# A change to a kernel

A Trainium2 kernel in raw Bass. Each change is traced through the code before it is run; then its result is given, and at the end why.

## The inputs

From the reference program:

~~~python
kernel_name = 'mk_adj_resnorm_d2_adj_64_948a06'
~~~

The reference program's inputs, by name, type and shape:

~~~text
x: float32 [128, 128, 64]
adj: float32 [128, 128, 128]
L0_gnn_W1: float32 [128, 192]
L0_gnn_b1: float32 [192]
L0_gnn_W2: float32 [192, 64]
L0_gnn_b2: float32 [64]
L1_gnn_W1: float32 [64, 64]
L1_gnn_b1: float32 [64]
L1_gnn_W2: float32 [64, 64]
L1_gnn_b2: float32 [64]
L1_gnn_W_ih: float32 [192, 64]
L1_gnn_b_ih: float32 [192]
L1_gnn_W_hh: float32 [192, 64]
L1_gnn_b_hh: float32 [192]
~~~

## The kernel

This version passes the check below. Parts that the changes do not touch are left out, as marked.

~~~python
from contextlib import ExitStack
import numpy as np
import concourse.bass as bass
from concourse import mybir
F32 = mybir.dt.float32
BF16 = mybir.dt.bfloat16
F16 = mybir.dt.float16
I32 = mybir.dt.int32
I16 = mybir.dt.int16
U16 = mybir.dt.uint16
F8 = mybir.dt.float8e5
ALU = mybir.AluOpType
ACT = mybir.ActivationFunctionType
AX = mybir.AxisListType
NB = 128
N = 128
F = 64
H = 192
GB = 8
NG = NB // GB
PG = GB // 2
NQ = NB // 4
HALF = 64
C0 = 9
C1 = 6
# ... lines 26 to 31 stand in the diff
B1_MOST = 128.0
WU_MOST = 32768.0
WG_MOST = 32768.0
NA = 4
RD = 5
CI = 0
CTR = CI + 128
CTX = CTR + 128
CTI = CTX + 128
CIO = CTI + 128
CTH = CIO + 64
CSL = CTH + NTH
CML = CSL + 3
CMR = CML + 128
CC0 = CMR + 256
CC1 = CC0 + 64
NC = CC1 + 64
ORDER = (
    ("psp23", "pd", "et", "te", "", "t", "r", "pedp", "r", "et", "erpe", "p", "ed4", "p", "re", "d", "p", "wpre0", "c1"),
    ("s2pd", "3pp", "", "t", "d", "tpp", "", "4teptn", "", "cdp", "d", "pl", "d", "wnd", "dd0p", "", "epdr", "", "d1p"),
)
LAST = (
    ("23st", "dt", "e", "tt", "de", "dnw", "d", "nd", "", "d", "d", "ndn", "d4d0", "nd", "d", "", "d1n", "", "n"),
# ... lines 55 to 61 stand in the diff
    "br bb da db dc dd dw dg dT0 dT1 dT2 dT3 dN0 dN1 dW0 dW1 dW2 dV0 dV1 dV2 out"
).split()
DENSE = (
    "nd mk sm gx gu gn ua st o0 xg m1 m2 msg gate yt "
    "stc xr sqx sqy xgc m1c m2c msc sig tanh "
    "hn in gt y lnx lny powx powy gd h dA dT0 dX0 out"
).split()
def constants():
    c = np.zeros((128, NC), np.float32)
    i = np.arange(128)
    before = i[:, None] <= i[None, :]
    c[:, CI:CI + 128] = np.eye(128)
    c[:, CTR:CTR + 128] = (before & (i[:, None] // HALF == i[None, :] // HALF)) + 128 * np.eye(128)
    c[:, CTX:CTX + 128] = np.eye(128, k=1) - np.eye(128)
    c[:, CTI:CTI + 128] = before
    c[:, CIO:CIO + 64] = np.arange(64)[None, :]
    c[:, CTH:CTH + NTH] = (C0 + C1 * np.arange(NTH))[None, :]
    c[:, CSL:CSL + 3] = i[:, None] == np.arange(3)[None, :]
    c[0, CML:CML + 128] = -C1
    c[1, CML:CML + 128] = -(C0 + 128)
    c[0, CMR:CMR + 256] = np.arange(256) % NV_MAX
    c[1, CMR:CMR + 256] = 1
    c[0:64, CC0:CC0 + 64] = np.eye(64) - 1 / 64
    c[64:128, CC1:CC1 + 64] = np.eye(64) - 1 / 64
    return c
def unit(u):
    g = min(u, NG - 1)
    c = slice(0, GB) if u < NG - 1 else slice(PG * (u - g), PG * (u - g) + PG)
    return g, c, slice(c.start * F, c.stop * F), g
def late(u):
    return u >= NG - 1
def gate(u):
    return [4 * u + k for k in ((1, 2, 3, 4) if u < NG else (2, 4, 1, 3))]
class Lane:
    def __init__(self, engine):
        self.engine = engine
        self.met = {}
    def wait_ge(self, sem, value):
        if value > self.met.get(sem.name, 0):
            self.engine.wait_ge(sem, value)
            self.met[sem.name] = value
class Banks:
    def __init__(self):
        self.gates = {6: [], 7: []}
        self.held = []
        self.turn = 0
    def spare(self, n=1):
        while len(self.held) > 2 - n:
            yield
    def take(self, n=1):
        b = min(x for x in (6, 7) if x not in self.held)
        if n == 1 and self.turn % 2 and not self.held:
            b = 7
# ... lines 115 to 124 stand in the diff
            stages[stage](*args)
    order(do)
DW = 7
GRAPH = (0, 2, 1, 3)
DG = 2 * (2 + 12 + 1)
def build(nc, adj, adjt, xt, xn, w1, w1bt, b1, w2, b2, w1g, b1g, w2g, b2g, wih, bih, whh, bhh, cst, out):
    ctx = ExitStack()
    with ctx:
        def sb(name, shape, dt=F32):
            return ctx.enter_context(nc.sbuf_tensor(name, shape, dt))
        main = {n: ctx.enter_context(nc.semaphore(n)) for n in MAIN}
        dense = {**main, **{n: ctx.enter_context(nc.semaphore("g_" + n)) for n in DENSE}}
        cs = sb("cs", [128, NC])
# ... lines 138 to 161 left out
        bp = sb("bp", [128, 3, H + F], BF16)
        be = sb("be", [128, H + F])
        br = sb("br", [128, H], BF16)
        br2 = sb("br2", [128, GB, F], BF16)
# ... lines 166 to 172 left out
        gbs = sb("gbs", [128, 3])
        HH = sb("HH", [128, 4, 128], F16)
        HL = sb("HL", [128, 4, 128], F16)
        XGh = sb("XGh", [128, 512], F16)
        XGl = sb("XGl", [128, 512], F16)
        AT = [sb(f"AT{i}", [128, GB, 128]) for i in range(NA)]
        XN = [sb(f"XN{i}", [128, GB, F]) for i in range(2)]
        XHL = [sb(f"XHL{i}", [128, GB, 2, F], F16) for i in range(2)]
# ... lines 181 to 187 stand in the diff
        DEG = sb("DEG", [128, GB])
        VE = sb("VE", [128, NB, 2])
        S2 = sb("S2", [128, NG])
        SQ = sb("SQ", [128, GB, F], BF16)
        SY = sb("SY", [128, GB, F], BF16)
        JK = sb("JK", [128, GB * F], BF16)
        SI = [sb(f"SI{i}", [128, GB, 2, 64], BF16) for i in range(2)]
        OV = [sb(f"OV{i}", [128, GB, 2, 64], BF16) for i in range(2)]
        AM = [sb(f"AM{i}", [128, 1280], I16) for i in range(2)]
        WM = [sb(f"WM{i}", [128, 1280], U16) for i in range(2)]
# ... lines 198 to 208 left out
        XR = [sb(f"XR{i}", [128, GB, F]) for i in range(2)]
        X1 = sb("X1", [128, GB, F])
        st = sb("st", [128, 5, GB])
        XG = [sb(f"XG{i}", [128, PG, 128]) for i in range(2)]
        M1 = sb("M1", [128, PG, 128])
        M2 = sb("M2", [128, GB, F])
# ... lines 215 to 223 left out
        Y = sb("Y", [128, GB, F])
        YO = sb("YO", [128, GB, F])
        PS = ctx.enter_context(nc.psum_tensor("PS", [128, 8, 512], F32))
# ... lines 227 to 230 left out
        ident = cs[:, CI:CI + 128]
# ... lines 232 to 239 left out
        def layer1_steps(do, bank, u):
# ... lines 241 to 251 left out
            for k, (name, sem) in enumerate((("xg", "xgc"), ("m1", "m1c"), ("m2", "m2c"), ("msg", "msc"))):
# ... lines 253 to 255 left out
                bank.give(here[0], sem, u + 1)
# ... lines 257 to 275 left out
            if u < NG:
# ... lines 277 to 282 left out
                step("gt", *here)
                if late(u):
                    bank.give(here[0], "gt", 2 * u + 1)
# ... lines 286 to 289 left out
                if not late(u):
                    bank.give(here[0], "in", u + 1)
                yield
                step("gt_in", *here)
                if late(u):
                    bank.give(here[0], "gt", 2 * u + 2)
# ... lines 296 to 307 left out
            if not late(u):
                step("y", *here)
                bank.give(here[0], "y", u + 1)
# ... lines 311 to 319 left out
            if late(u):
                bank.give(here[0], "lny", 2 * u + 2)
# ... lines 322 to 326 left out
        def main_order(do):
            bank = Banks()
            def ranks(g):
                do("mask", g)
                yield
                for q in (2 * g, 2 * g + 1):
                    yield from bank.spare()
                    here = bank.take()
                    do("rank_n", q, *here)
                    bank.give(here[0], "q8", q + 1)
                    yield
                do("split_x", g)
                yield
                do("count", g)
                yield
# ... lines 342 to 348 stand in the diff
                do("rank_t", q, *here)
                bank.give(here[0], "am", q + 1)
                yield
                yield from bank.spare()
                here = bank.take()
                do("rank_ov", q, *here)
                bank.give(here[0], "ao", q + 1)
                yield
                do("words", q)
                yield
            def turns(q):
                for k in range(2):
                    yield from bank.spare()
                    here = bank.take()
                    do("x_turn", q, k, *here)
                    bank.give(here[0], "xe", 2 * q + k + 1)
                    yield
            def prep(q):
                yield from bank.spare()
                here = bank.take()
                do("ov", q, *here)
                bank.give(here[0], "ov", q + 1)
                yield
                if q:
                    yield from table(q)
                    yield from turns(q)
                    for k in range(2):
# ... lines 376 to 379 left out
                        do("v_low", q, k, *here)
                        bank.give(here[0], "vl", 2 * q + k + 1)
                        yield
                else:
# ... lines 384 to 390 left out
                    for k in range(2):
                        do("v_low", q, k, *both[k])
                        bank.give(both[k][0], "vl", 2 * q + k + 1)
# ... lines 394 to 397 left out
                do("surplus", q, *here)
                bank.give(here[0], "nnc", q + 1)
                yield
            def tail(q):
                yield from bank.spare()
                here = bank.take()
                do("s_ov", q, *here)
                bank.give(here[0], "so", q + 1)
# ... lines 406 to 583 left out
        def tensor_main(e):
            pe, s = Lane(e), main
            def rank_n(q, b, gates):
                g, c = q // 2, 4 * (q % 2)
                pe.wait_ge(s["cb"], 1)
                pe.wait_ge(s["mask"], g + 1)
# ... lines 590 to 594 left out
            def off(g, b, gates):
                pe.wait_ge(s["nv"], g + 1)
                for name, v in gates:
                    pe.wait_ge(s[name], v)
                e.matmul(PS[:, b, 0:2 * GB], tri[:], NV[:].rearrange("p b k -> p (b k)"), start=True, stop=True).then_inc(s["off"], 1)
            def ov(q, b, gates):
                g, c = q // 2, 4 * (q % 2)
                pe.wait_ge(s["ss"], g + 1)
                for name, v in gates:
                    pe.wait_ge(s[name], v)
                e.matmul(PS[:, b, :], shf[:], SI[g % 2][:, c:c + 4, :, :].rearrange("p b k n -> p (b k n)"), start=True,
                         stop=True).then_inc(s["od"], 1)
            def rank_t(q, b, gates):
                g, c = q // 2, 4 * (q % 2)
                for name, v in gates:
                    pe.wait_ge(s[name], v)
                e.matmul(PS[:, b, :], trt[:], MT[g % 3][:, c:c + 4, :], start=True, stop=True).then_inc(s["rt"], 1)
            def rank_ov(q, b, gates):
                g, c = q // 2, 4 * (q % 2)
                pe.wait_ge(s["ov"], q + 1)
                for name, v in gates:
                    pe.wait_ge(s[name], v)
                e.matmul(PS[:, b, 0:256], mlr[:, 0:128], mlr[:, 128:384], start=True, stop=False)
                for i in range(4):
                    for h in range(2):
                        k = slice(64 * h, 64 * h + 64)
                        o = PS[k, b, 64 * i:64 * i + 64]
                        e.matmul(o, Q8[g % 2][:, c + i, k], OV[g % 2][:, c + i, h, :], start=False, stop=False)
                        e.matmul(o, N12[g % 2][:, c + i, h:h + 1].to_broadcast([128, 64]), SI[g % 2][:, c + i, h, :],
                                 start=False, stop=(i == 3))
# ... lines 625 to 628 left out
                last.then_inc(s["gov"], 1)
            def x_turn(q, k, b, gates):
                g, c = q // 2, 4 * (q % 2) + 2 * k
                pe.wait_ge(s["xl"], g + 1)
                pe.wait_ge(s["ov"], q + 1)
# ... lines 634 to 642 left out
            def v(q, k, b, gates):
                pe.wait_ge(s["ones"], 1)
                pe.wait_ge(s["br"], 1)
                pe.wait_ge(s["wv"], 1)
# ... lines 647 to 649 left out
                e.matmul(PS[:, b, :].rearrange("p (j n) -> p j n", j=2)[:, :, 0:H], on1[:], br[:].unsqueeze(1).to_broadcast([128, 2, H]),
# ... lines 651 to 657 left out
            def v_low(q, k, b, gates):
                pe.wait_ge(s["vh"], 2 * q + k + 1)
                pe.wait_ge(s["cb"], 1)
                e.matmul(PS[:, b, :].rearrange("p (j n) -> p j n", j=2)[:, :, 0:H], nid[:], VN[q % 2][:, 0, 2 * k:2 * k + 2, :],
                         start=False, stop=True, skip_group_check=True).then_inc(s["vm"], 1)
            def surplus(q, b, gates):
                g, c = q // 2, 4 * (q % 2)
                pe.wait_ge(s["nvc"], 2 * g + 2)
# ... lines 666 to 669 left out
                for i in range(4):
                    m = c + GRAPH[i]
                    last = e.matmul(PS[:, b, 128 * i:128 * i + 128], NVC[g % 2][:, m:m + 1].to_broadcast([128, 128]),
                                    idb[:], start=False, stop=(i == 3))
                last.then_inc(s["nn"], 1)
            def seeds(q):
                b, x = 3 * (q % 2), XE[q % 4]
                pe.wait_ge(s["sy"], 9 * (q - 1))
# ... lines 678 to 711 left out
            def round_a(q, n):
# ... lines 713 to 715 left out
                if n > 1:
                    pe.wait_ge(s["sx"], 9 * q + n - 1)
                wide(q, VA[q % 3], d, cols)
                paired(q, VA[q % 3], d, cols).then_inc(s["gx"], 1)
            def round_b(q, n):
                d, cols = steps(q + 1, 1, n)
                if n == 1:
                    pe.wait_ge(s["sw"], q + 1)
                    pe.wait_ge(s["sx"], 9 * q + 9)
                    wide(q, VA[q % 3], SW[:], nat)
                    paired(q, VA[q % 3], SW[:], nat)
                else:
                    pe.wait_ge(s["sy"], 9 * q + n - 1)
                paired(q, VB[q % 3], d, cols)
                wide(q, VB[q % 3], d, cols).then_inc(s["gy"], 1)
            def s_ov(q, b, gates):
                ac = AC[q % 3]
                pe.wait_ge(s["wv"], 2)
                pe.wait_ge(s["sy"], 9 * q + C1)
# ... lines 735 to 744 left out
            def out0_a(q, b, gates):
                ac = AC[q % 3]
                pe.wait_ge(s["sy"], 9 * q + 9)
# ... lines 748 to 763 left out
            def out0_c(q, b, gates):
# ... lines 765 to 769 left out
            def fsum(b, gates):
                pe.wait_ge(s["flag"], 2)
# ... lines 772 to 775 left out
                last.then_inc(s["fsum"], 1)
# ... lines 777 to 821 left out
        def vector_layer1(e, ve, s):
            def squares1(u, h):
                g, c, w, p = unit(u)
                if late(u) and h == 0:
                    ve.wait_ge(s["xr"], 2 * g + c.stop // 4)
                    ve.wait_ge(s["xg"], p)
                    ve.wait_ge(s["powx"], 2 * p)
                    e.tensor_tensor(X1[:, c, :], XR[g % 2][:, c, :], XR[g % 2][:, c, :], ALU.mult).then_inc(s["sqx"], 1)
                    ve.wait_ge(s["sqx"], 2 * u + 1)
                    e.tensor_reduce(st[:, 0, c], X1[:, c, :], AX.X, ALU.add).then_inc(s["sqx"], 1)
            def scale1(u, h):
                g, c, w, p = unit(u)
                if late(u) and h == 0:
                    ve.wait_ge(s["powx"], 2 * u + 2)
                    e.tensor_tensor(X1[:, c, :], XR[g % 2][:, c, :], st[:, 1, c].unsqueeze(2).to_broadcast([128, PG, F]),
                                    ALU.mult).then_inc(s["lnx"], 2)
            def gt(u, b, gates):
                g, c, w, p = unit(u)
                if late(u):
# ... lines 841 to 843 left out
                    e.scalar_tensor_tensor(GT[:, w], PS[:, b, w], gbs[:, 2:3], GR[:, w], ALU.add, ALU.mult).then_inc(s["gt"], 1)
            def gt_in(u, b, gates):
                g, c, w, p = unit(u)
                if late(u):
                    ve.wait_ge(s["gate"], gate(u)[3])
                    ve.wait_ge(s["gt"], 2 * u + 1)
                    e.tensor_tensor(GT[:, w], PS[:, b, w], GT[:, w], ALU.add).then_inc(s["gt"], 1)
            def gd(u):
                g, c, w, p = unit(u)
                if late(u):
# ... lines 854 to 857 left out
                    e.tensor_tensor(GT[:, w], GT[:, w], GZ[:, w], ALU.mult).then_inc(s["gd"], 1)
            def h(u):
                g, c, w, p = unit(u)
                if late(u):
                    ve.wait_ge(s["gd"], 3 * u + 2)
                    e.tensor_tensor(GT[:, w], GT[:, w], GN[:, w], ALU.add).then_inc(s["gd"], 1)
                    ve.wait_ge(s["gd"], 3 * u + 3)
                    e.tensor_tensor(GT[:, w], GT[:, w], XGf[u % 2][:, w], ALU.add).then_inc(s["h"], 1)
            def squares2(u, h, b, gates):
                g, c, w, p = unit(u)
                if late(u) and h == 0:
                    ve.wait_ge(s["sqy"], 2 * u + 1)
                    ve.wait_ge(s["powy"], 2 * p)
                    e.tensor_reduce(st[:, 2, c], YO[:, c, :], AX.X, ALU.add).then_inc(s["sqy"], 1)
            def scale2(u, h, b, gates):
                g, c, w, p = unit(u)
                if late(u) and h == 0:
                    ve.wait_ge(s["powy"], 2 * u + 2)
                    e.tensor_tensor(YO[:, c, :], PS[:, b, w].rearrange("p (b n) -> p b n", n=F),
                                    st[:, 3, c].unsqueeze(2).to_broadcast([128, PG, F]), ALU.mult).then_inc(s["lny"], 2)
            return {"squares1": squares1, "scale1": scale1, "gt": gt, "gt_in": gt_in, "gd": gd, "h": h, "squares2": squares2,
                    "scale2": scale2}
        def vector_main(e):
            ve, s = Lane(e), main
            def consts():
                ve.wait_ge(s["dc"], 16)
                e.tensor_copy(idb[:], cs[:, CI:CI + 128])
                e.tensor_scalar(nid[:], cs[:, CI:CI + 128], -1.0, None, ALU.mult)
                e.tensor_copy(trt[:], cs[:, CTR:CTR + 128])
                e.tensor_copy(shf[:], cs[:, CTX:CTX + 128])
                e.tensor_copy(tri[:], cs[:, CTI:CTI + 128])
                e.tensor_copy(iot[:], cs[:, CIO:CIO + 64])
                e.tensor_copy(mlr[:], cs[:, CML:CML + 384])
                e.tensor_tensor(CC[:], cs[:, CC0:CC0 + 64], cs[:, CC1:CC1 + 64], ALU.add)
                e.tensor_copy(BDC[:, 0:64], cs[:, CC0:CC0 + 64])
                e.tensor_copy(BDC[:, 64:128], cs[:, CC1:CC1 + 64]).then_inc(s["cb"], 1)
            def mask(g):
                ve.wait_ge(s[f"dT{g % NA}"], 16 * (g // NA + 1))
# ... lines 896 to 932 stand in the diff
                ve.wait_ge(s["ms"], 1)
                ve.wait_ge(s[f"dW{(q - 2) % 3}"], 64 * ((q - 2) // 3 + 1) if q > 1 else 0)
                e.tensor_tensor(WM[q % 2][:], c7[:], AM[q % 2][:].bitcast(U16), ALU.logical_shift_left).then_inc(s["wm"], 1)
            def dgen(t, m):
                last = m + 5
                ve.wait_ge(s[f"dW{t % 3}"], 64 * (t // 3 + 1) if t < NQ else 0)
# ... lines 939 to 948 left out
            def switch(q):
                ve.wait_ge(s[f"dW{q % 3}"], 64 * (q // 3 + 1))
                ve.wait_ge(s["gy"], 9 * (q - 1) + 1)
                e.tensor_scalar(SW[:].rearrange("p i n -> p (i n)"), CW[q % 3][:, 0, second], 28.0, 2.0, ALU.is_equal,
                                ALU.mult).then_inc(s["sw"], 1)
            def round_a(q, n):
# ... lines 955 to 959 left out
                else:
                    ve.wait_ge(s["sx"], 9 * q + n - 1)
                cols = front if n <= C1 else nat
                dst = tiles(ac[:])[:, :, cols]
                e.scalar_tensor_tensor(dst, tiles(PS[:, b:b + 3, :])[:, :, cols], 0.0, dst, ALU.max, ALU.add).then_inc(s["sx"], 1)
            def round_b(q, n):
                b = 3 * (q % 2)
                ve.wait_ge(s["gy"], 9 * q + n)
                if n == 1:
                    ve.wait_ge(s["sx"], 9 * q + 9)
                else:
                    ve.wait_ge(s["sy"], 9 * q + n - 1)
                cols = back if n <= C1 else nat
                dst = tiles(AC[q % 3][:])[:, :, cols]
                e.scalar_tensor_tensor(dst, tiles(PS[:, b:b + 3, :])[:, :, cols], 0.0, dst, ALU.max,
                                       ALU.add).then_inc(s["sy"], 1)
            def wide_w():
                ve.wait_ge(s["da"], 16 * 4)
                e.tensor_scalar(wuv[:, 1, :], wa[:, 1, :], 0.5 * SCALE, None, ALU.mult)
                e.tensor_tensor(wus[:], wa[:, 0, :], wa[:, 1, :], ALU.add).then_inc(s["bp"], 1)
                ve.wait_ge(s["bp"], 1)
                e.tensor_scalar(wuv[:, 0, :], wus[:], SCALE, None, ALU.mult)
                e.tensor_scalar(wus[:], wus[:], SCALE, None, ALU.mult).then_inc(s["bp"], 1)
                e.tensor_copy(wxh[:, 1, :], wuv[:, 1, :])
                ve.wait_ge(s["bp"], 2)
                e.tensor_copy(wxh[:, 0, :], wus[:]).then_inc(s["bp"], 1)
                ve.wait_ge(s["bp"], 3)
                e.tensor_tensor(wxl[:, 1, :], wuv[:, 1, :], wxh[:, 1, :], ALU.subtract)
                e.tensor_tensor(wxl[:, 0, :], wus[:], wxh[:, 0, :], ALU.subtract).then_inc(s["wv"], 1)
                ve.wait_ge(s["bb"], 6)
                ve.wait_ge(s["ms"], 1)
                for k in range(3):
                    r = slice(32 * k, 32 * k + 1)
                    e.tensor_copy(br[r], bp[r, k, 0:H])
                    last = e.tensor_copy(br2[r], bp[r, k, H:H + F].unsqueeze(1).to_broadcast([1, GB, F]))
                last.then_inc(s["br"], 1)
            def fold():
                ve.wait_ge(s["dw"], 16 * DW)
                ve.wait_ge(s["ms"], 1)
                e.tensor_reduce(wst[:, 0:3], w2r[:], AX.X, ALU.add)
                e.tensor_reduce(wst[:, 3:4], b2r[:], AX.X, ALU.add).then_inc(s["bp"], 1)
                ve.wait_ge(s["bp"], 4)
                e.scalar_tensor_tensor(w2c[:], wst[:, 0:3].unsqueeze(2).to_broadcast([128, 3, F]), -1.0 / F, w2r[:],
                                       ALU.mult, ALU.add)
                e.scalar_tensor_tensor(b2c[:], wst[:, 3:4].to_broadcast([128, F]), -1.0 / F, b2r[:], ALU.mult,
                                       ALU.add).then_inc(s["bp"], 1)
                ve.wait_ge(s["bp"], 5)
                e.tensor_scalar(w2s[:], w2c[:], 1.0 / SCALE, None, ALU.mult)
                e.tensor_copy(b2x[:, 0, :], b2c[:]).then_inc(s["bp"], 1)
                for k in range(2):
                    ve.wait_ge(s["bp"], 6 + 2 * k)
                    e.tensor_tensor(b2t[:], b2t[:] if k else b2c[:], b2x[:, k, :], ALU.subtract).then_inc(s["bp"], 1)
                    ve.wait_ge(s["bp"], 7 + 2 * k)
                    e.tensor_copy(b2x[:, k + 1, :], b2t[:]).then_inc(s["bp" if k == 0 else "wv"], 1)
            def bias():
                ve.wait_ge(s["dg"], 16 * DG)
                e.tensor_tensor(gbs[:, 0:2], gb[:, 0:2], gb[:, 3:5], ALU.add)
                e.tensor_scalar(gbs[:, 2:3], gb[:, 5:6], SCALE, None, ALU.mult)
                for t in (BD1, BI, BH):
                    last = e.tensor_scalar(t[:], t[:], SCALE, None, ALU.mult)
                last.then_inc(s["gbs"], 1)
                ve.wait_ge(s["gbs"], 1)
                e.tensor_copy(HH[:, 0, :], BD1[:])
                e.tensor_copy(HH[:, 1:4, :], BH[:]).then_inc(s["bhl"], 1)
                ve.wait_ge(s["bhl"], 1)
                e.tensor_tensor(HL[:, 0, :], BD1[:], HH[:, 0, :], ALU.subtract)
                e.tensor_tensor(HL[:, 1:4, :], BH[:], HH[:, 1:4, :], ALU.subtract).then_inc(s["bhl"], 1)
# ... lines 1027 to 1033 stand in the diff
                e.tensor_reduce(ft[:, 3:4], wst[:, 4:6], AX.X, ALU.max)
                e.tensor_reduce(ft[:, 4:5], wst[:, 4:6], AX.X, ALU.min)
                e.tensor_reduce(ft[:, 6:7], wus[:], AX.X, ALU.max, apply_absolute_value=True)
                ve.wait_ge(s["gbs"], 1)
                e.tensor_reduce(ft[:, 7:8], BD1[:], AX.X, ALU.max, apply_absolute_value=True)
                e.tensor_reduce(ft[:, 8:9], BH[:].rearrange("p k n -> p (k n)"), AX.X, ALU.max, apply_absolute_value=True)
                e.tensor_reduce(ft[:, 5:6], bs[:, 0:H], AX.X, ALU.max, apply_absolute_value=True).then_inc(s["flag"], 1)
                ve.wait_ge(s["flag"], 1)
                for k, (bound, op) in enumerate(((NV_MAX + 0.5, ALU.is_gt), (S2_MOST, ALU.is_gt), (S2_LEAST, ALU.is_lt),
                                                 (CN_MOST, ALU.is_gt),
                                                 (CN_LEAST, ALU.is_lt), (B1_MOST, ALU.is_gt), (WU_MOST, ALU.is_gt),
                                                 (WG_MOST, ALU.is_gt), (WG_MOST, ALU.is_gt))):
                    last = e.tensor_scalar(fb[:, k:k + 1], ft[:, k:k + 1], bound, None, op)
                last.then_inc(s["flag"], 1)
# ... lines 1048 to 1054 stand in the diff
        def vector_dense(e):
            ve, s = Lane(e), dense
            def mask(g):
                ve.wait_ge(s["dA"], 16)
                e.tensor_scalar(AT[1][:], AT[1][:], 0.0, None, ALU.is_gt).then_inc(s["mk"], 1)
                ve.wait_ge(s["mk"], 1)
                e.tensor_reduce(DEG[:], AT[1][:], AX.X, ALU.add).then_inc(s["nd"], 1)
            def source(p, m):
# ... lines 1063 to 1070 left out
                e.scalar_tensor_tensor(t, src, -2.0, AC[0][:, a:a + 1, 0:H].to_broadcast([128, 4, H]), ALU.mult,
                                       ALU.add).then_inc(s["sm"], 1)
                ve.wait_ge(s["sm"], 4 * m + 1)
                e.scalar_tensor_tensor(t, t, 0.0, AT[1][:, 2 * p + a, 4 * r:4 * r + 4].unsqueeze(2).to_broadcast([128, 4, H]),
                                       ALU.max, ALU.mult).then_inc(s["sm"], 1)
                ve.wait_ge(s["sm"], 4 * m + 2)
                e.tensor_reduce(part, t.rearrange("p d n -> p n d"), AX.X, ALU.add).then_inc(s["sm"], 1)
# ... lines 1078 to 1081 left out
                else:
                    e.tensor_tensor(total, total, part, ALU.add).then_inc(s["sm"], 1)
            def out0(p, b, gates):
                ve.wait_ge(s["o0"], p + 1)
                ve.wait_ge(s["nd"], 1)
                for c in range(2):
                    k = 2 * p + c
                    last = e.scalar_tensor_tensor(XR[0][:, k, :], b2c[:], DEG[:, k:k + 1], PS[:, b, 64 * c:64 * c + 64],
                                                  ALU.mult, ALU.add)
                last.then_inc(s["gx"], 1)
            follow(dense_order, {"mask": mask, "source": source, "out0": out0})
        def scalar_layer1(e, ac, s, parts):
            def squares1(u, h):
                if late(u):
                    return
                ac.wait_ge(s["xr"], parts * (u + 1))
# ... lines 1098 to 1101 left out
            def scale1(u, h):
# ... lines 1103 to 1106 left out
                for k in range(4 * h, 4 * h + 4):
                    last = e.activation(X1[:, k, :], XR[u % 2][:, k, :], ACT.Copy, scale=st[:, 1, k:k + 1])
                last.then_inc(s["lnx"], 1)
            def xg(u, b, gates):
# ... lines 1111 to 1116 left out
                e.activation(XGf[u % 2][:, w], PS[:, b, w], ACT.Copy).then_inc(s["xgc"], 1)
            def m1(u, b, gates):
                g, c, w, p = unit(u)
                ac.wait_ge(s["m1"], u + 1)
                ac.wait_ge(s["gt"], 2 * p)
                ac.wait_ge(s["gbs"], 1)
# ... lines 1123 to 1131 left out
            def gate_i(u, k, b, gates):
                g, c, w, p = unit(u)
                ac.wait_ge(s["gate"], gate(u)[k])
                ac.wait_ge(s["gbs"], 1)
                dst = GZ if k else GR
                e.activation(dst[:, w], PS[:, b, w], ACT.Sigmoid, bias=gbs[:, k:k + 1], scale=1.0 / SCALE).then_inc(s["sig"], 1)
            def gate_hn(u, b, gates):
# ... lines 1139 to 1142 left out
                e.activation(GT[:], PS[:, b, :], ACT.Identity, bias=gbs[:, 2:3]).then_inc(s["hn"], 1)
            def gate_in(u, b, gates):
# ... lines 1145 to 1148 left out
                e.activation(M1f, PS[:, b, :], ACT.Copy).then_inc(s["in"], 1)
            def tanh(u):
                g, c, w, p = unit(u)
                ac.wait_ge(s["gt"], 2 * u + 2)
                e.activation(GN[:, w], GT[:, w], ACT.Tanh, bias=gb[:, 2:3], scale=1.0 / SCALE).then_inc(s["tanh"], 1)
            def y(u, b, gates):
                ac.wait_ge(s["yt"], 2 * u + 2)
                ac.wait_ge(s["lny"], 2 * u)
                e.activation(Y[:].rearrange("p b n -> p (b n)"), PS[:, b, :], ACT.Copy).then_inc(s["y"], 1)
# ... lines 1158 to 1170 left out
            def scale2(u, h, b, gates):
# ... lines 1172 to 1175 left out
                for k in range(4 * h, 4 * h + 4):
                    last = e.activation(YO[:, k, :], Y[:, k, :], ACT.Copy, scale=st[:, 3, k:k + 1])
# ... lines 1178 to 1181 left out
        def scalar_main(e):
            ac, s = Lane(e), main
            def rank_n(q, b, gates):
                g, c = q // 2, 4 * (q % 2)
                ac.wait_ge(s["rn"], q + 1)
                ac.wait_ge(s["gov"], 2 * (g - 1))
                e.activation(Q8[g % 2][:, c:c + 4, :].rearrange("p b n -> p (b n)"), PS[:, b, :], ACT.Copy).then_inc(s["q8"], 1)
            def split_x(g):
                ac.wait_ge(s[f"dN{g % 2}"], 16 * (g // 2 + 1))
                ac.wait_ge(s["xt"], 4 * (g - 1))
                e.activation(XHL[g % 2][:, :, 0, :], XN[g % 2][:], ACT.Copy).then_inc(s["xh"], 1)
                ac.wait_ge(s["s2"], g)
# ... lines 1194 to 1199 stand in the diff
                ac.wait_ge(s["xt"], 2 * (q - 4) + 2)
                e.activation(OV[g % 2][:, c:c + 4, :, :].rearrange("p b k n -> p (b k n)"), PS[:, b, :], ACT.Identity,
                             bias=cs[:, CI:CI + 1]).then_inc(s["ov"], 1)
            def rank_t(q, b, gates):
                am = AM[q % 2]
                src = PS[:, b, :].rearrange("p (i n) -> p i n", i=4)
                ac.wait_ge(s["rt"], q + 1)
                ac.wait_ge(s["wm"], q - 1)
                for h in range(2):
                    k = slice(64 * h, 64 * h + 64)
                    e.activation(graphs(am[k])[:, :, 64 - 64 * h:192 - 64 * h], src[k], ACT.Copy, scale=2.0, bias=-258.0)
                e.activation(am[:, second].rearrange("p (i n) -> p i n", i=4), src, ACT.Copy, scale=2.0,
                             bias=-272.0).then_inc(s["am"], 1)
            def rank_ov(q, b, gates):
                ac.wait_ge(s["gov"], q + 1)
                for h in range(2):
                    k = slice(64 * h, 64 * h + 64)
                    e.activation(graphs(AM[q % 2][k])[:, :, 128 * h:128 * h + 64],
                                 PS[k, b, 0:256].rearrange("p (i n) -> p i n", i=4), ACT.Copy, scale=2.0, bias=-2.0)
                ac.wait_ge(s["o0"], q - 3)
                e.activation(OT[q % 4][:].rearrange("p i n -> p (i n)"), PS[:, b, 256:512].bitcast(BF16),
                             ACT.Copy).then_inc(s["ao"], 1)
            def x_turn(q, k, b, gates):
                ac.wait_ge(s["xt"], 2 * q + k + 1)
                ac.wait_ge(s["o0"], q - 3)
                e.activation(XE[q % 4][:, 2 * k:2 * k + 2, :].rearrange("p i n -> p (i n)"), PS[:, b, :],
                             ACT.Copy).then_inc(s["xe"], 1)
            def v(q, k, b, gates):
                ac.wait_ge(s["vpr"], 2 * q + k + 1)
                ac.wait_ge(s[f"dV{(q - 2) % 3}"], 64 * ((q - 2) // 3 + 1) if q > 1 else 0)
                e.activation(VN[q % 2][:, 0, 2 * k:2 * k + 2, :], PS[:, b, :].rearrange("p (a n) -> p a n", a=2)[:, :, 0:H],
                             ACT.Copy).then_inc(s["vh"], 1)
            def v_low(q, k, b, gates):
                ac.wait_ge(s["vm"], 2 * q + k + 1)
                e.activation(VN[q % 2][:, 1, 2 * k:2 * k + 2, :], PS[:, b, :].rearrange("p (a n) -> p a n", a=2)[:, :, 0:H],
                             ACT.Copy).then_inc(s["vl"], 1)
            def surplus(q, b, gates):
                ac.wait_ge(s["nn"], q + 1)
                ac.wait_ge(s["im"], 2 * (q - 1))
                nnb = NNB[q % 2][:].rearrange("p i n -> p (i n)")
                e.activation(nnb[:, 0:512], PS[:, b, :], ACT.Copy)
                for a in range(2):
                    h = slice(64 * a, 64 * a + 64)
                    last = e.activation(nnb[h, 512:768], PS[h, b, 256 * a:256 * a + 256], ACT.Copy)
                last.then_inc(s["nnc"], 1)
            def seeds(q):
# ... lines 1246 to 1251 left out
            def s_ov(q, b, gates):
                ac.wait_ge(s["sov"], q + 1)
                ac.wait_ge(s["o0"], q - 1)
                e.activation(SO[q % 2][:].rearrange("p i n -> p (i n)"), PS[:, b, 0:256], ACT.Copy).then_inc(s["so"], 1)
            def out0_c(q, b, gates):
                g, c = q // 2, slice(4 * (q % 2), 4 * (q % 2) + 4)
                ac.wait_ge(s["o0"], q + 1)
                ac.wait_ge(s["lnx"], 2 * (g - 1))
                e.activation(XR[g % 2][:, c, :].rearrange("p b n -> p (b n)"), PS[:, b, 0:256], ACT.Copy).then_inc(s["xr"], 1)
            def fold():
                ac.wait_ge(s["dw"], 16 * DW)
                ac.wait_ge(s["s2"], 1)
# ... lines 1264 to 1271 stand in the diff
            ac, s = Lane(e), {**dense, "xr": dense["gx"]}
            def products(p, gates):
                ac.wait_ge(s["gu"], p + 1)
                ac.wait_ge(s["sm"], 256 * p)
                e.activation(AC[0][:, 0:2, 0:2 * H], PS[:, 6:8, 0:2 * H], ACT.Copy).then_inc(s["ua"], 1)
            def stp(p, b, gates):
                ac.wait_ge(s["st"], p + 1)
                ac.wait_ge(s["o0"], p)
                e.activation(NNB[0][:, 0:2, :].rearrange("p i n -> p (i n)"), PS[:, b, 0:256], ACT.Copy)
                e.activation(NNB[0][0:64, 2:4, :].rearrange("p i n -> p (i n)"), PS[0:64, b, 256:512], ACT.Copy).then_inc(s["stc"], 1)
            follow(dense_order, {"products": products, "stp": stp, **scalar_layer1(e, ac, s, PG)})
        def gpsimd_layer1(e, po, s):
            def power1(u):
                g, c, w, p = unit(u)
                po.wait_ge(s["ms"], 1)
                po.wait_ge(s["sqx"], 2 * u + 2)
                po.wait_ge(s["lnx"], 2 * p)
                e.tensor_scalar(st[:, 1, c], st[:, 0, c], F * EPS, 1.0 / F, ALU.add, ALU.mult).then_inc(s["powx"], 1)
                po.wait_ge(s["powx"], 2 * u + 1)
                e.tensor_tensor(st[:, 1, c], st[:, 1, c], st[:, 4, c], ALU.pow).then_inc(s["powx"], 1)
            def power2(u):
                g, c, w, p = unit(u)
                po.wait_ge(s["sqy"], 2 * u + 2)
                po.wait_ge(s["lny"], 2 * p)
                e.tensor_scalar(st[:, 3, c], st[:, 2, c], F * EPS, 1.0 / F, ALU.add, ALU.mult).then_inc(s["powy"], 1)
                po.wait_ge(s["powy"], 2 * u + 1)
                e.tensor_tensor(st[:, 3, c], st[:, 3, c], st[:, 4, c], ALU.pow).then_inc(s["powy"], 1)
            def gt(u, b, gates):
                if late(u):
                    return
                po.wait_ge(s["hn"], u + 1)
                po.wait_ge(s["sig"], 2 * u + 1)
                e.tensor_tensor(GT[:], GT[:], GR[:], ALU.mult).then_inc(s["gt"], 1)
            def gt_in(u, b, gates):
                if late(u):
                    return
                po.wait_ge(s["in"], u + 1)
                po.wait_ge(s["gt"], 2 * u + 1)
                e.tensor_tensor(GT[:], GT[:], M1f, ALU.add).then_inc(s["gt"], 1)
            def gd(u):
                if late(u):
                    return
                po.wait_ge(s["tanh"], u + 1)
                e.tensor_tensor(GT[:], XGf[u % 2], GN[:], ALU.subtract).then_inc(s["gd"], 1)
                po.wait_ge(s["gd"], 3 * u + 1)
                po.wait_ge(s["sig"], 2 * u + 2)
                e.tensor_tensor(GT[:], GT[:], GZ[:], ALU.mult).then_inc(s["gd"], 1)
            def h(u):
                if late(u):
                    return
                po.wait_ge(s["gd"], 3 * u + 2)
                e.tensor_tensor(GT[:], GT[:], GN[:], ALU.add).then_inc(s["gd"], 1)
                po.wait_ge(s["gd"], 3 * u + 3)
                e.tensor_tensor(GT[:], GT[:], XGf[u % 2], ALU.add).then_inc(s["h"], 1)
            return {"power1": power1, "gt": gt, "gt_in": gt_in, "gd": gd, "h": h, "power2": power2}
        def gpsimd_main(e):
            po, s = Lane(e), main
            def setup():
# ... lines 1330 to 1334 left out
            def parts():
                po.wait_ge(s["db"], 32)
                e.tensor_scalar(be[:, 0:H], bs[:, 0:H], -0.5 * SCALE, None, ALU.mult)
                e.tensor_copy(be[:, H:H + F], bs[:, H:H + F]).then_inc(s["bb"], 1)
                for k in range(3):
                    po.wait_ge(s["bb"], 2 * k + 1)
                    e.tensor_copy(bp[:, k, :], be[:]).then_inc(s["bb"], 1)
                    if k < 2:
                        po.wait_ge(s["bb"], 2 * k + 2)
                        e.tensor_tensor(be[:], be[:], bp[:, k, :], ALU.subtract).then_inc(s["bb"], 1)
            def split_xg(u):
                if not late(u):
                    po.wait_ge(s["xgc"], u + 1)
                    po.wait_ge(s["gate"], 4 * u)
                    e.tensor_tensor(XGl[:], XGf[u % 2], XGh[:], ALU.subtract).then_inc(s["xgl"], 1)
# ... lines 1350 to 1355 stand in the diff
            def seeds(q):
                t = tiles(AC[q % 3][:])
                po.wait_ge(s["nnc"], q + 1)
                for k, h in enumerate((slice(0, 4), slice(4, 6))):
                    po.wait_ge(s["ini"], 2 * q + k + 1)
# ... lines 1361 to 1367 stand in the diff
            sy, s = Lane(e), main
            def load(g):
                if g == 0:
                    e.dma_start(cs[:], cst).then_inc(s["dc"], 16)
                c = slice(g * GB, (g + 1) * GB)
                sy.wait_ge(s["msg"], g - NA + 1)
                e.dma_start(AT[g % NA][:], adjt[:, c, :]).then_inc(s[f"dT{g % NA}"], 16)
                sy.wait_ge(s["xl"], g - 1)
                sy.wait_ge(s["s2"], g - 1)
                e.dma_start(XN[g % 2][:], xn[:, c, :]).then_inc(s[f"dN{g % 2}"], 16)
            def words(q):
                d, wm = s[f"dW{q % 3}"], WM[q % 2]
                sy.wait_ge(s["wm"], q + 1)
                sy.wait_ge(s["dd"], RD * (q - 1))
                for h in range(2):
                    k = slice(64 * h, 64 * h + 64)
                    e.dma_start(CW[q % 3][k, 0, :], wm[0:64, :]).then_inc(d, 16)
                    e.dma_start(CW[(q + 1) % 3][k, 1, :], wm[64:128, :]).then_inc(d, 16)
            def v_out(q):
                d, vn = s[f"dV{q % 3}"], VN[q % 2]
                sy.wait_ge(s["vl"], 2 * q + 2)
# ... lines 1389 to 1392 left out
            def weights():
                e.dma_start(bs[:, 0:H], b1.rearrange("(a n) -> a n", a=1).to_broadcast([128, H])).then_inc(s["db"], 16)
                e.dma_start(bs[:, H:H + F], b2g.rearrange("(a n) -> a n", a=1).to_broadcast([128, F])).then_inc(s["db"], 16)
# ... lines 1396 to 1399 left out
                sy.wait_ge(s["ms"], 1)
# ... lines 1401 to 1405 left out
                e.dma_start(b2r[:], b2.rearrange("(a n) -> a n", a=1).to_broadcast([128, F])).then_inc(d, 16)
# ... lines 1407 to 1419 left out
            def store(u):
                g, c, w, p = unit(u)
                sy.wait_ge(s["lny"], 2 * u + 2)
                e.dma_start(out[:, g * GB + c.start:g * GB + c.stop, :], YO[:, c, :]).then_inc(s["out"], 16)
            follow(main_order, {"load": load, "weights": weights, "weights1": weights1, "words": words, "v_out": v_out, "store": store})
            sy.wait_ge(s["out"], 16 * (NG + 1))
            sy.wait_ge(s["flag"], 3)
        def sync_dense(e, gv):
            sy, s = Lane(e), dense
# ... lines 1429 to 1433 left out
            def store(g):
                sy.wait_ge(s["lny"], 2)
                e.dma_start(out[:, here, :], YO[:]).then_inc(s["out"], 16)
            follow(dense_order, {"load": load, "store": store})
            sy.wait_ge(s["out"], 16)
# ... lines 1439 to 1496 left out
~~~

## The check

Each version is built for the chip and then run in the instruction-level simulator with its race detector on. The run must end, and the outputs must be finite and agree with the reference within bounds. A version can fail by a data race, a semaphore race, a deadlock, NaN or inf, wrong values, a read of memory that it has not written, or a refusal by the build. The simulator fills memory that was never written with NaN and refuses most reads of bytes that still belong to an earlier tile.

## Change 1, to the kernel above

~~~diff
--- before.py
+++ after.py
@@ -26,6 +26,7 @@
 NV_MAX = 64
 NTH = -(-(HALF - C0) // C1)
 EPS = 1e-5
+WHOLE = 12582912.0
 SCALE = 256.0
 S2_MOST, S2_LEAST = 16384.0, 32.0
 CN_MOST, CN_LEAST = 4.0, 1.0 / 64
@@ -55,7 +56,7 @@
     ("t", "d", "e", "etd", "23e", "n", "tetedd", "d", "nddd", "d", "dned", "enne4", "", "", "", "nn", "dd", "", "dnd"),
 )
 MAIN = (
-    "cb mask ct cm nv nvc ss od wm vl sx sy xr gt y wv bp gbs flag fsum "
+    "cb mask ct cm nv nvc ss ve od wm vl sx sy xr gt y wv bp gbs flag fsum "
     "rn off rt gov xt vpr vm nn seed gx gy sw sov o0 xg m1 m2 msg gate yt "
     "xh s2 q8 am ao xe vh nnc ini so sqx sqy xgc m1c m2c msc sig tanh cn "
     "ms lnx lny ones hn in xgl bhl ov xl im clr powx powy gd h "
@@ -115,10 +116,10 @@
         self.turn += 1
         self.held += range(b, b + n)
         return b, [gate for i in range(n) for gate in self.gates[b + i]]
-    def give(self, b, name, value, n=1):
+    def give(self, b, name, value, n=1, also=None):
         for k in range(b, b + n):
             self.held.remove(k)
-            self.gates[k] = [(name, value)]
+            self.gates[k] = [(name, value)] + ([also] if also else [])
 def follow(order, stages):
     def do(stage, *args):
         if stage in stages:
@@ -181,7 +182,7 @@
         MT = [sb(f"MT{i}", [128, GB, 128], BF16) for i in range(3)]
         Q8 = [sb(f"Q8{i}", [128, GB, 128], BF16) for i in range(2)]
         CT = sb("CT", [128, GB, 2])
-        CM = sb("CM", [128, GB, 2, NTH])
+        CM = sb("CM", [128, GB, 2])
         NV = sb("NV", [128, GB, 2], BF16)
         N12 = [sb(f"N12{i}", [128, GB, 2], BF16) for i in range(2)]
         NVC = [sb(f"NVC{i}", [128, GB], BF16) for i in range(2)]
@@ -342,7 +343,7 @@
                 yield from bank.spare()
                 here = bank.take()
                 do("off", g, *here)
-                bank.give(here[0], "ss", g + 1)
+                bank.give(here[0], "ss", g + 1, also=("ve", g + 1))
             def table(q):
                 yield from bank.spare()
                 here = bank.take()
@@ -896,37 +897,12 @@
                 ve.wait_ge(s["nn"], 2 * (g - 2))
                 ve.wait_ge(s["o0"], 2 * (g - 2))
                 e.tensor_scalar(MT[g % 3][:], AT[g % NA][:], 0.0, None, ALU.is_gt).then_inc(s["mask"], 1)
-            def count(g):
-                i = g % 2
-                ve.wait_ge(s["q8"], 2 * g + 2)
-                ends = Q8[i][:].rearrange("p b (k n) -> p b k n", k=2)[:, :, :, 63]
-                ve.wait_ge(s["cm"], g)
-                e.tensor_scalar(CT[:], ends, 127.5, -128.0, ALU.is_gt, ALU.mult).then_inc(s["ct"], 1)
-                ve.wait_ge(s["ct"], 2 * g + 1)
-                e.tensor_tensor(CT[:], CT[:], ends, ALU.add).then_inc(s["ct"], 1)
-                ve.wait_ge(s["ct"], 2 * g + 2)
-                e.tensor_tensor(CM[:], CT[:].unsqueeze(3).to_broadcast([128, GB, 2, NTH]),
-                                cs[:, CTH:CTH + NTH].unsqueeze(1).unsqueeze(1).to_broadcast([128, GB, 2, NTH]),
-                                ALU.is_gt).then_inc(s["cm"], 1)
-                ve.wait_ge(s["cm"], g + 1)
-                ve.wait_ge(s["off"], g)
-                with nc.allow_low_precision(reason="counts up to 10"):
-                    e.tensor_reduce(NV[:], CM[:], AX.X, ALU.add).then_inc(s["nv"], 1)
-                ve.wait_ge(s["nv"], g + 1)
-                ve.wait_ge(s["gov"], 2 * (g - 1))
-                ve.wait_ge(s["nn"], 2 * (g - 1))
-                e.tensor_scalar(N12[i][:], NV[:], float(C1), None, ALU.mult)
-                e.tensor_tensor(NVC[i][:], NV[:, :, 0], NV[:, :, 1], ALU.add).then_inc(s["nvc"], 1)
-                ve.wait_ge(s["nvc"], 2 * g + 1)
-                e.tensor_scalar(NVC[i][:], NVC[i][:], -float(C1), -2.0 * C0, ALU.mult, ALU.add).then_inc(s["nvc"], 1)
             def off(g, b, gates):
                 io = iot[:].unsqueeze(1).to_broadcast([128, 2 * GB, 64])
                 ve.wait_ge(s["off"], g + 1)
                 ve.wait_ge(s["gov"], 2 * (g - 1))
                 e.tensor_tensor(SI[g % 2][:].rearrange("p b k n -> p (b k) n"), io,
-                                PS[:, b, 0:2 * GB].unsqueeze(2).to_broadcast([128, 2 * GB, 64]), ALU.is_ge)
-                e.tensor_copy(VE[:, g * GB:(g + 1) * GB, :].rearrange("p b k -> p (b k)"),
-                              PS[:, b, 0:2 * GB]).then_inc(s["ss"], 1)
+                                PS[:, b, 0:2 * GB].unsqueeze(2).to_broadcast([128, 2 * GB, 64]), ALU.is_ge).then_inc(s["ss"], 1)
             def words(q):
                 ve.wait_ge(s["am"], q + 1)
                 ve.wait_ge(s["ao"], q + 1)
@@ -1027,7 +1003,7 @@
             def flag():
                 ve.wait_ge(s["s2"], NG)
                 ve.wait_ge(s["cn"], 2)
-                ve.wait_ge(s["ss"], NG)
+                ve.wait_ge(s["ve"], NG)
                 e.tensor_reduce(ft[:, 0:1], VE[:].rearrange("p b k -> p (b k)"), AX.X, ALU.max)
                 e.tensor_reduce(ft[:, 1:2], S2[:], AX.X, ALU.max)
                 e.tensor_reduce(ft[:, 2:3], S2[:], AX.X, ALU.min)
@@ -1048,7 +1024,7 @@
             def fsum(b, gates):
                 ve.wait_ge(s["fsum"], 1)
                 e.tensor_copy(fi[:], PS[0:1, b, 0:1]).then_inc(s["flag"], 1)
-            follow(main_order, {"consts": consts, "mask": mask, "count": count, "off": off, "words": words,
+            follow(main_order, {"consts": consts, "mask": mask, "off": off, "words": words,
                                 "dgen": dgen, "switch": switch, "round_a": round_a, "round_b": round_b,
                                 "wide_w": wide_w, "fold": fold, "bias": bias, "flag": flag, "fsum": fsum,
                                 **vector_layer1(e, ve, s)})
@@ -1194,6 +1170,10 @@
                 ac.wait_ge(s["cn"], 2 if g else 0)
                 e.activation(JK[:], XN[g % 2][:].rearrange("p b n -> p (b n)"), ACT.Square,
                              accum_out=S2[:, g:g + 1]).then_inc(s["s2"], 1)
+            def off(g, b, gates):
+                ac.wait_ge(s["off"], g + 1)
+                e.activation(VE[:, g * GB:(g + 1) * GB, :].rearrange("p b k -> p (b k)"), PS[:, b, 0:2 * GB],
+                             ACT.Copy).then_inc(s["ve"], 1)
             def ov(q, b, gates):
                 g, c = q // 2, 4 * (q % 2)
                 ac.wait_ge(s["od"], q + 1)
@@ -1264,8 +1244,8 @@
                 for k in range(2):
                     ac.wait_ge(s["cn"], k)
                     e.activation(JK[:, 0:F], wbt[:, k, :], ACT.Square, accum_out=wst[:, 4 + k:5 + k]).then_inc(s["cn"], 1)
-            follow(main_order, {"rank_n": rank_n, "split_x": split_x, "ov": ov, "rank_t": rank_t, "rank_ov": rank_ov, "x_turn": x_turn,
-                                "v": v, "v_low": v_low, "surplus": surplus, "seeds": seeds, "s_ov": s_ov, "out0_c": out0_c,
+            follow(main_order, {"rank_n": rank_n, "split_x": split_x, "off": off, "ov": ov, "rank_t": rank_t, "rank_ov": rank_ov,
+                                "x_turn": x_turn, "v": v, "v_low": v_low, "surplus": surplus, "seeds": seeds, "s_ov": s_ov, "out0_c": out0_c,
                                 "fold": fold,
                                 **scalar_layer1(e, ac, s, 2)})
         def scalar_dense(e):
@@ -1350,6 +1330,30 @@
             def split_x(g):
                 po.wait_ge(s["xh"], g + 1)
                 e.tensor_tensor(XHL[g % 2][:, :, 1, :], XN[g % 2][:], XHL[g % 2][:, :, 0, :], ALU.subtract).then_inc(s["xl"], 1)
+            def count(g):
+                i = g % 2
+                po.wait_ge(s["q8"], 2 * g + 2)
+                ends = Q8[i][:].rearrange("p b (k n) -> p b k n", k=2)[:, :, :, 63]
+                po.wait_ge(s["cm"], g)
+                e.tensor_scalar(CT[:], ends, 127.5, -128.0, ALU.is_gt, ALU.mult).then_inc(s["ct"], 1)
+                po.wait_ge(s["ct"], 4 * g + 1)
+                e.tensor_tensor(CT[:], CT[:], ends, ALU.add).then_inc(s["ct"], 1)
+                po.wait_ge(s["ct"], 4 * g + 2)
+                e.tensor_scalar(CT[:], CT[:], 1 / C1, (C1 - C0 - 1) / C1 - (C1 - 1) / (2 * C1), ALU.mult, ALU.add).then_inc(s["ct"], 1)
+                po.wait_ge(s["ct"], 4 * g + 3)
+                e.tensor_scalar(CT[:], CT[:], WHOLE, None, ALU.add).then_inc(s["ct"], 1)
+                po.wait_ge(s["ct"], 4 * g + 4)
+                e.tensor_scalar(CM[:], CT[:], -WHOLE, None, ALU.add).then_inc(s["cm"], 1)
+                po.wait_ge(s["cm"], g + 1)
+                po.wait_ge(s["off"], g)
+                e.tensor_scalar(NV[:], CM[:], 0.0, None, ALU.max).then_inc(s["nv"], 1)
+                po.wait_ge(s["nv"], g + 1)
+                po.wait_ge(s["gov"], 2 * (g - 1))
+                po.wait_ge(s["nn"], 2 * (g - 1))
+                e.tensor_scalar(N12[i][:], NV[:], float(C1), None, ALU.mult)
+                e.tensor_tensor(NVC[i][:], NV[:, :, 0], NV[:, :, 1], ALU.add).then_inc(s["nvc"], 1)
+                po.wait_ge(s["nvc"], 2 * g + 1)
+                e.tensor_scalar(NVC[i][:], NVC[i][:], -float(C1), -2.0 * C0, ALU.mult, ALU.add).then_inc(s["nvc"], 1)
             def clear(q):
                 po.wait_ge(s["o0"], q - 2)
                 e.memset(outer(tiles(AC[q % 3][:])), 0.0).then_inc(s["clr"], 1)
@@ -1361,7 +1365,7 @@
                     e.tensor_tensor(t[:, h, nat], t[:, h, nat], NNB[q % 2][:, h, :], ALU.mult).then_inc(s["im"], 1)
             def dgen(t, m):
                 po.wait_ge(s["dd"], RD * t + m + 1)
-            follow(main_order, {"setup": setup, "parts": parts, "split_x": split_x, "split_xg": split_xg, "clear": clear, "seeds": seeds, "dgen": dgen, **gpsimd_layer1(e, po, s)})
+            follow(main_order, {"setup": setup, "parts": parts, "count": count, "split_x": split_x, "split_xg": split_xg, "clear": clear, "seeds": seeds, "dgen": dgen, **gpsimd_layer1(e, po, s)})
         def gpsimd_dense(e):
             follow(dense_order, gpsimd_layer1(e, Lane(e), dense))
         def sync_main(e):
~~~

### Trace

1. The hunks, in order.
- Adds the constant `WHOLE = 12582912.0`.
- Adds semaphore "ve" to `MAIN`.
- `Banks.give` takes `also`, a second gate for a bank.
- `CM` shrinks from [128, GB, 2, NTH] to [128, GB, 2].
- `main_order`: the bank of `off` is given back on "ss" and "ve", both at g + 1.
- Vector: `count` is removed; `off` loses its copy into `VE`, and "ss" now rides on the `SI` write.
- `flag` waits "ve" instead of "ss".
- Vector's stage list loses `count`.
- Scalar gains `off`, which copies PS[:, b, 0:16] into `VE` and increments "ve".
- Scalar's stage list gains `off`.
- GpSimd gains `count`, over Q8, CT, CM, NV, N12, NVC and the semaphores ct, cm, nv, nvc.
- GpSimd's stage list gains `count`.

2. `WHOLE` and the arithmetic. NTH = ceil(55/6) = 10, so the thresholds are 9, 15, ..., 63. The old NV is the number of them below CT, which is floor((CT - 4)/6) clamped at 0. The new value before rounding is CT/6 - 4/6 - 5/12.
- CT = 9: 0.833 - 0.417 = 0.417, rounds to 0; old 0.
- CT = 10: 1 - 0.417 = 0.583, rounds to 1; old 1.
- CT = 64: 10 - 0.417 = 9.58, rounds to 10; old 10.
- CT = 0: -1.083, rounds to -1, and `max` makes 0.

The distance from a tie is at least 1/12, far above fp32 error. WHOLE is 1.5·2^23, where fp32 spacing is 1, and CT is F32 and stored between the two adds. The values are right, and 0 to 10 is exact in BF16.

3. Semaphore counts in the new `count`. "ct" rises four times per group: waits 4g+1, +2, +3, +4. For g = 0 these are 1 to 4, for g = 1 they are 5 to 8, and for g = 15 they are 61 to 64. "cm", "nv" rise once and "nvc" twice, as before. Each read of a predecessor's output has a wait, which the Trainium skill asks for where cores differ. All increments of ct, cm, nv and nvc in the main path now come from one engine. No count is off.

4. Legality on GpSimd. The operands are Q8, CT, CM, NV, N12 and NVC, all made by `sb`, so SBUF; none is PSUM. The ops are `tensor_scalar` and `tensor_tensor` with is_gt, mult, add and max; GpSimd already runs both instructions, with mult and add, in `power1` and elsewhere. The low-precision reduce is gone, so its permission is not needed. CM shrinks; space does not grow.

5. Bank gate for `off`. The next PE user loops `for name, v in gates: pe.wait_ge(s[name], v)`, so with both entries it waits for Vector's "ss" and Scalar's "ve". `self.gates[k] = [(name, value)] + ([also] if also else [])` closes the overwrite question. `flag` waits ve ≥ NG before the reduce over `VE`, so that read is also covered.

6. Do Vector and Scalar touch the same bank together? Vector `off` waits `s["off"]`, g + 1, and reads PS[:, b, 0:16]. Scalar `off` waits the same value and reads the same elements. Neither waits for "ss" or "ve". The Trainium skill's PSUM page says any two engines in one bank × quadrant at once collide, reads against reads included. In the old code both reads were on Vector. Nothing orders these two now. Whether the simulator counts two reads is not settled here, so the fault stands as real on the chip and possible in the check.

7. WAR for Q8, CT and NV. CT and CM are used by one engine with waits. The NV write waits off ≥ g, so the PE has finished with the previous NV. The Q8 rewrite by Scalar for group g + 2 waits gov ≥ 2(g+1), behind PE `off(g)`, which waited nv ≥ g + 1, behind both reads of `ends`. These close.

8. Who orders N12 before its reader? The GpSimd order in group g is: NV with inc nv; wait nv; waits gov and nn; N12 write without increment; NVC write, nvc = 2g+1; NVC write, nvc = 2g+2. The reader is PE `rank_ov`: `N12[g % 2][:, c + i, h:h + 1].to_broadcast([128, 64])`. Its printed waits are `pe.wait_ge(s["ov"], q + 1)` and the bank gates.

Chain back from "ov" at q + 1: Scalar `ov` waits "od"; PE `ov` waits ss ≥ g + 1; Vector `off` waits off ≥ g + 1; PE `off` waits nv ≥ g + 1. "nv" is incremented before the N12 write. The chain therefore proves NV done and says nothing of N12.

In the old code `count(g)` ran on Vector ahead of `off(g)` on Vector, so "ss" came after N12 on the same in-order queue. The move removed that implied edge.

9. Could the PE have met "nvc" elsewhere? `surplus(q)` waits `s["nvc"], 2 * g + 2`. In `prep(q)` for q > 0 the order is `ov`, `table(q)`, `turns(q)`, the v stages, then `surplus`.
- q = 1, g = 0: `surplus(0)` may already have met nvc ≥ 2, if `prep(0)` runs ahead; the q = 0 branch is partly left out.
- q = 2, g = 1: `rank_ov(2)` reads N12[1]. The latest surplus in prep order is `surplus(1)`, which needs nvc ≥ 2 only. N12 of group 1 is covered by nvc ≥ 3.
- q = 30, g = 15: `surplus(29)` gives nvc ≥ 30, while nvc ≥ 31 is needed.

So every even q ≥ 2 lacks the edge.

10. Do the gates or another GpSimd semaphore supply it? Gates for banks 6 and 7 name stages such as "q8", "ss"/"ve", "am", "ov", "xe" and "vl". None of these is incremented by GpSimd after count(1). "xl" g + 1 comes from `split_x(g)`, which `ranks` places before `count(g)`. "q8" of the following group waits gov of an earlier one, not nvc. "am" in `rank_t` waits rt and wm, and wm of earlier words, again with no nvc. Nothing printed joins GpSimd's N12 write to `rank_ov(2)`.

Timing may put the write well ahead, since PE, Vector, Scalar and PE legs lie between. The two accesses are still unordered.

11. NVC. `surplus` waits nvc ≥ 2g + 2 on the PE, so its read is ordered. The N12 rewrite waits gov ≥ 2(g-1), after group g - 2's last `rank_ov`, so the reverse direction is ordered.

12. Deadlock. GpSimd `count(g)` waits q8, off, gov and nn of earlier stages, the same values as Vector did. It sits in `main_order` at the same place. In-order lanes over one common order add no cycle, since each wait names an earlier stage.

13. Weighing. Two unordered pairs were found. First in strength is the N12 write on GpSimd against the `rank_ov` read on the PE, a write against a read, absent an edge on every schedule. Second is the pair of PSUM reads of `off`'s bank. The arithmetic and counts are sound, so a data race is the expected first failure; a pass would need a wait that the printed `rank_ov` does not have.

Verdict before the run: it fails with a data race (chance of passing: 6 in 100).

### Result

The version failed with a data race.

~~~text
PsumBankConflict: PSUM bank conflict (core 0): Activation READ(PS) and the earlier DVE READ(PS) both use PSUM bank 6, partitions 0-31, and nothing orders them: the earlier instruction is DVE instruction #12 and engine Activation is only synchronized with DVE instructions through #11.
Prior Instruction I-10622 : DVE TensorTensor wait:S[off]>=1 out=[dt.bfloat16@SI0_set:[[1024, 128], [1, 1024]]] in=[dt.bfloat16@iot_set:[[64, 128], [0, 16], [1, 64]], dt.float32@PS_set+3072:[[4096, 128], [1, 16], [0, 64]]] op=AluOpType.is_ge  update:S[ss]++1
Current Instruction I-12945 : ACT Activation wait:S[off]>=1 out=[dt.float32@VE_set:[[256, 128], [1, 16]]] in=[dt.float32@PS_set+3072:[[4096, 128], [1, 16]], 0, 1, 0] func=ActivationFunctionType.Copy  update:S[ve]++1
~~~

## Trying a fix

Step 6 found this fault: Vector I-10622 and Scalar I-12945 both read PSUM bank 6 after only `off` ≥ 1. Scalar `off` must wait for `ss` at g + 1. Steps 8 to 10 found a second fault at `rank_ov`, mended here with `nvc`.

~~~diff
--- before.py
+++ after.py
@@ -613,4 +613,5 @@
             def rank_ov(q, b, gates):
                 g, c = q // 2, 4 * (q % 2)
+                pe.wait_ge(s["nvc"], 2 * g + 2)
                 pe.wait_ge(s["ov"], q + 1)
                 for name, v in gates:
@@ -1173,4 +1174,5 @@
             def off(g, b, gates):
                 ac.wait_ge(s["off"], g + 1)
+                ac.wait_ge(s["ss"], g + 1)
                 e.activation(VE[:, g * GB:(g + 1) * GB, :].rearrange("p b k -> p (b k)"), PS[:, b, 0:2 * GB],
                              ACT.Copy).then_inc(s["ve"], 1)
~~~

`ss` rises when Vector's read of the bank completes, so Scalar's read follows it. `nvc` at 2g + 2 follows the N12 write on GpSimd's in-order queue, so `rank_ov` reads finished counts. Both waits name stages placed earlier or at the same place in the common order, so a cycle is unlikely. The risk left is an edge in unprinted lines that Vector's `count` used to supply. Chance of passing: 85 in 100.

The patched version passed the check.

The run confirms that ordering Scalar's read behind "ss" cures the reported conflict (not run on a chip). The `rank_ov` wait was not tested alone, and the try's "found a second fault" states as found what depends on left-out order lines. For N12 alone, "nvc" at 2g + 1 would do: 2g + 2 also waits for the second NVC write.

## Why change 1 failed

The deciding rule is on the Trainium skill's PSUM page: two engines in one bank × quadrant at once collide, reads against reads included. Before the change one in-order queue held both reads. The page measured a ScalarE read with a VectorE read raising the error, with colliding readers mostly getting wrong data (less for smaller footprints), so a chip would be harmed wherever they overlap, which the shared wait makes likely.

The trace in hindsight. Step 6's doubt, "Whether the simulator counts two reads is not settled here", is settled: it does.

Step 13 put the other pair "First in strength"; the message reports the bank reads.

Step 10 is overclaimed: "Nothing printed joins GpSimd's N12 write to `rank_ov(2)`". PE `off(g + 1)` waits nv ≥ g + 2, which GpSimd raises after issuing N12 of group g and after waiting on its own later "nvc". Whether that stage precedes `rank_ov(2g)` rests on left-out order lines (for g = 15 there is no `off(16)`, so this route cannot cover q = 30). Step 9's "every even q ≥ 2 lacks the edge" and step 13's "on every schedule" are therefore unproven. Step 12 also leans on that order.

The N12 hazard was not run alone; the patched version orders that read with "nvc" at 2g + 2.

To carry over. When part of a stage moves to another engine, check whether both engines now touch the same PSUM bank and quadrant with nothing that orders the two accesses, since read against read collides too. A wait of both on one shared semaphore value does not order them, and a gate for the bank's next user does not separate them. Check also that completions formerly implied by the old engine's queue are still ordered before their readers, directly or through a chain that starts at a semaphore raised by the write itself or by a later compute instruction or drain of its engine.
